# A change to a kernel

A Trainium2 kernel in Tile for eight cores. Each change is traced through the code before it is run; then its result is given, and at the end why.

## The inputs

From the reference program:

~~~python
kernel_name = 'mk_seq_postln_d1_jaxref_r4_fb3145'
~~~

The reference program's inputs, by name, type and shape, before any split over the cores:

~~~text
L0_attn_hidden_states: bfloat16 [8, 2048, 256]
L0_attn_in_proj_w: bfloat16 [1024, 256]
L0_attn_conv1d_w: bfloat16 [512, 4]
L0_attn_conv1d_b: bfloat16 [512]
L0_attn_x_proj_w: bfloat16 [48, 512]
L0_attn_dt_proj_w: bfloat16 [512, 16]
L0_attn_dt_proj_b: bfloat16 [512]
L0_attn_A_log: bfloat16 [512, 16]
L0_attn_D_param: bfloat16 [512]
L0_attn_out_proj_w: bfloat16 [256, 512]
L0_ffn_gate_w: bfloat16 [8, 256]
L0_ffn_ln_w: bfloat16 [256]
L0_ffn_ln_b: bfloat16 [256]
L0_ffn_fc1s: bfloat16 [8, 1024, 256]
L0_ffn_b1s: bfloat16 [8, 1024]
L0_ffn_fc2s: bfloat16 [8, 256, 1024]
L0_ffn_b2s: bfloat16 [8, 256]
~~~

## The kernel

This version passes the check below. Parts that the changes do not touch are left out, as marked.

~~~python
from concourse import mybir
import concourse.bass as bass
from concourse.libnrt import PhysicalAddress, get_dma_mask_from_physical, logical_to_physical_core_id
from concourse.masks import make_identity
from concourse.kernels.custom_comms.mesh import tile_mesh_allgather_device, tile_mesh_alltoall_device
F32 = mybir.dt.float32
BF = mybir.dt.bfloat16
I32 = mybir.dt.int32
AF = mybir.ActivationFunctionType
OP = mybir.AluOpType
AX = mybir.AxisListType
ET = mybir.EngineType
PSUM = bass.MemoryType.PSUM
DRAM = bass.MemoryType.DRAM
L, DM, DI, NS = 2048, 256, 512, 16
T = 1024
NCH = T // 128
NE, FF, CAP = 8, 1024, 32
KTOP = 2048.0
EPS = 1e-5
NTH = 7
BASE, SIZE = (0, 12), (12, 4)
GROUPS = [list(range(8))]
def input_shard_spec():
    return {"L0_attn_hidden_states": (("core_a", "core_b", "hbm"), None, None)}
def kernel(tc, ins, outs):
    nc = tc.nc
    I = {k[3:]: v for k, v in ins.items()}
    hid = I["attn_hidden_states"][0]
    with tc.tile_pool(name="const", bufs=1) as cp, tc.tile_pool(name="dram", bufs=1, space=DRAM) as dp:
        ident = cp.tile([128, 128], BF, name="ident")
        make_identity(nc, ident[:])
        xr = cp.tile([128, 16, 264], F32, name="xr")
        yb = cp.tile([128, 16, 256], BF, name="yb")
        st = cp.tile([128, 16, 2], F32, name="st")
        qv = cp.tile([128, 16, 8], F32, name="qv")
        sc = cp.tile([128, 16, 8], F32, name="sc")
        gsb = cp.tile([128, 8], F32, name="gsb")
        ones = cp.tile([128, 128], BF, name="ones")
        nc.vector.memset(ones[:], 1.0)
        mhalf = cp.tile([128, NCH], F32, name="mhalf")
        nc.gpsimd.memset(mhalf[:], -0.5)
        def rsqrt(out, v):
            n = out.shape[1]
            nc.gpsimd.tensor_scalar(out, v, EPS, None, OP.add)
            nc.gpsimd.tensor_tensor(out, out, mhalf[:, 0:n].unsqueeze(2), OP.pow)
        iot = cp.tile([128, CAP, 8], BF, name="iot")
        nc.gpsimd.iota(iot[:], [[1, CAP], [0, 8]], base=0, channel_multiplier=0, allow_small_or_imprecise_dtypes=True)
        tri = cp.tile([128, 128], BF, name="tri")
        nc.gpsimd.affine_select(tri[:], ones[:], pattern=[[1, 128]], compare_op=OP.is_gt, fill=0.0, base=0, channel_multiplier=-1)
        onef = cp.tile([128, 128], F32, name="onef")
        nc.gpsimd.memset(onef[:], 1.0)
        jt, j78, kt, th0, dt8 = (cp.tile([128, NTH], F32, name=k) for k in ("jt", "j78", "kt", "th0", "dt8"))
        for j in range(NTH):
            nc.gpsimd.memset(jt[:, j:j + 1], j + 1.0)
            nc.gpsimd.memset(j78[:, j:j + 1], (j + 1.0) * 7.0 / 8.0)
            nc.gpsimd.memset(kt[:, j:j + 1], 16384.0 - (KTOP if j < 4 else 2 * KTOP))
            nc.gpsimd.memset(th0[:, j:j + 1], 8.0 ** -(j + 1))
            nc.gpsimd.memset(dt8[:, j:j + 1], 8.0 ** -(j + 1) - (8.0 ** -(j + 2) if j < NTH - 1 else 0.0))
        fc1d = dp.tile([8, 128, 2, 1024], BF, name="fc1d")
        fc2d = dp.tile([8, 128, 8, 256], BF, name="fc2d")
        def ln1(h):
            sl = slice(h * NCH, (h + 1) * NCH)
            m, v = st[:, sl, 0:1], st[:, sl, 1:2]
            q, w1, q2, nb, q22, nb2 = (qv[:, sl, i:i + 1] for i in range(6))
            V = nc.vector
            B3 = [128, NCH, 8]
            lt = sc[:, sl, :]
            V.tensor_tensor(lt, gsb[:].unsqueeze(1).broadcast_to(B3), m.broadcast_to(B3), OP.mult)
            V.tensor_tensor(lt, xr[:, sl, 256:264], lt, OP.subtract)
            V.tensor_tensor(lt, lt, q.broadcast_to(B3), OP.mult)
            V.tensor_reduce(w1, lt, AX.X, OP.max)
            V.tensor_tensor(lt, lt, w1.broadcast_to(B3), OP.subtract)
            nc.scalar.activation(lt, lt, AF.Exp)
            V.tensor_reduce(w1, lt, AX.X, OP.add)
            V.reciprocal(w1, w1)
            V.tensor_tensor(lt, lt, w1.broadcast_to(B3), OP.mult)
            yield
            V.tensor_tensor(w1, q, q, OP.mult)
            V.tensor_tensor(w1, w1, v, OP.mult)
            rsqrt(w1, w1)
            yield
            yield
            yield
            V.tensor_tensor(q2, q, w1, OP.mult)
            V.scalar_tensor_tensor(nb, m, -1.0, q2, OP.mult, OP.mult)
            V.tensor_scalar(q22, q, 2.0, None, OP.mult)
            V.scalar_tensor_tensor(nb2, m, -1.0, q22, OP.mult, OP.mult)
            yield
            for c in range(h * NCH, (h + 1) * NCH):
                nc.scalar.activation(yb[:, c, :], xr[:, c, 0:256], AF.Identity, bias=qv[:, c, 3:4], scale=qv[:, c, 2:3])
                nc.scalar.activation(xr[:, c, 0:256], xr[:, c, 0:256], AF.Identity, bias=qv[:, c, 5:6], scale=qv[:, c, 4:5])
                yield
        with tc.tile_pool(name="mw", bufs=1) as mw, \
             tc.tile_pool(name="mm", bufs=2) as mm, \
             tc.tile_pool(name="mps", bufs=2, space=PSUM) as ps, \
             tc.tile_pool(name="yps", bufs=1, space=PSUM) as yps:
            winT = mw.tile([128, 2, 1024], BF, name="winT")
            nc.sync.dma_start_transpose(out=winT[:, :, 0:512], in_=I["attn_in_proj_w"][0:512, :])
            hTs = []
            for h in range(2):
                hT = mm.tile([128, 2, T], BF, name="hT")
                hTs.append(hT)
            nc.sync.dma_start_transpose(out=hTs[0][:], in_=hid[0:T, :])
            nc.sync.dma_start_transpose(out=winT[:, :, 512:1024], in_=I["attn_in_proj_w"][512:1024, :])
            xpT = mw.tile([128, 4, 48], BF, name="xpT")
            nc.sync.dma_start_transpose(out=xpT[:], in_=I["attn_x_proj_w"][:, :])
            wo = mw.tile([128, 4, 272], BF, name="wo")
            nc.sync.dma_start_transpose(out=wo[:, :, 0:256], in_=I["attn_out_proj_w"][:, :])
            nc.sync.dma_start_transpose(out=hTs[1][:], in_=hid[T:2 * T, :])
            cwb = mw.tile([128, 4, 4], BF, name="cwb")
            nc.scalar.dma_start(out=cwb[:], in_=I["attn_conv1d_w"].rearrange("(t p) k -> p t k", p=128))
            vb = mw.tile([128, 3, 4], BF, name="vb")
# ... lines 114 to 116 left out
            dtwn = mw.tile([128, 4, 16], BF, name="dtwn")
            nc.scalar.dma_start(out=dtwn[:], in_=I["attn_dt_proj_w"].rearrange("(t p) k -> p t k", p=128))
            alb = mw.tile([128, 4, 16], BF, name="alb")
            nc.scalar.dma_start(out=alb[:], in_=I["attn_A_log"].rearrange("(t p) k -> p t k", p=128))
            gwn = mw.tile([8, 256], BF, name="gwn")
            nc.scalar.dma_start(out=gwn[:], in_=I["ffn_gate_w"][:, :])
            won = mm.tile([128, 2, 1024], BF, name="wst", bufs=1)[:, :, 0:512]
            nc.scalar.dma_start(out=won, in_=I["attn_out_proj_w"].rearrange("(k p) d -> p k d", p=128))
            cwf = mw.tile([128, 4, 4], F32, name="cwf")
            nc.vector.tensor_copy(cwf[:], cwb[:])
            dgw = mw.tile([128, 4, 4, 128], BF, name="dgw")
            for d in range(4):
                for k in range(4):
                    nc.vector.tensor_scalar(dgw[:, d, k, :], ident[:], cwf[:, d, k:k + 1], None, OP.mult)
            vf = mw.tile([128, 3, 4], F32, name="vf")
            nc.vector.tensor_copy(vf[:], vb[:])
            negA = mw.tile([128, 4, 16], F32, name="negA")
            nc.scalar.activation(negA[:], alb[:], AF.Exp)
            nc.vector.tensor_scalar(negA[:], negA[:], -1.0, None, OP.mult)
            dgD = mw.tile([128, 4, 128], BF, name="dgD")
            dtwT = mw.tile([16, 512], BF, name="dtwT")
            gT = mw.tile([128, 2, 8], BF, name="gT")
            xcar = mw.tile([128, 4, 3], BF, name="xcar")
            hcar = mw.tile([128, 64], F32, name="hcar")
            crow = [dp.tile([16, T], BF, name=f"crow{h}") for h in range(2)]
            warm = ps.tile([128, 512], F32, name="warm", tag="misc")
            for i in range(28):
                nc.tensor.matmul(warm[:, 0:128], ident[:], ident[:], start=True, stop=True)
            def setup_small():
                tp = ps.tile([128, 512], BF, name="tp", tag="misc")
                for d in range(4):
                    nc.tensor.transpose(tp[0:16, d * 128:(d + 1) * 128], dtwn[:, d, :], ident[:])
                nc.vector.tensor_copy(dtwT[:], tp[0:16, 0:512])
            def setup_gate():
                for d in range(4):
                    nc.vector.tensor_scalar(dgD[:, d, :], ident[:], vf[:, 2, d:d + 1], None, OP.mult)
                tp = ps.tile([128, 512], BF, name="tp", tag="misc")
                for k in range(2):
                    nc.tensor.transpose(tp[:, k * 8:(k + 1) * 8], gwn[:, k * 128:(k + 1) * 128], ident[0:8, 0:8])
                nc.vector.tensor_copy(gT[:], tp[:, 0:16].rearrange("p (k e) -> p k e", k=2))
                tg = ps.tile([128, 512], F32, name="tg", tag="misc")
                for d in range(4):
                    for k in range(2):
                        nc.tensor.matmul(tg[:, d * 8:(d + 1) * 8], won[:, k, d * 128:(d + 1) * 128], gT[:, k, :], start=(k == 0), stop=(k == 1))
                for k in range(2):
                    nc.tensor.matmul(tg[:, 32:40], ones[:], gT[:, k, :], start=(k == 0), stop=(k == 1))
                nc.vector.tensor_copy(wo[:, :, 256:264], tg[:, 0:32].rearrange("p (k e) -> p k e", k=4))
                nc.vector.tensor_copy(gsb[:], tg[:, 32:40])
            S = {}
            def proj(h, fill, evac):
                if h == 0:
                    p = ps.tile([128, T], F32, name="bu")
                    for nb in range(2):
                        fill(p[:, nb * 512:(nb + 1) * 512], nb)
                    evac(p[:], slice(0, T))
                else:
                    for nb in range(2):
                        p = ps.tile([128, 512], F32, name="p", tag="misc")
                        fill(p[:], nb)
                        evac(p[:], slice(nb * 512, (nb + 1) * 512))
            def prologue(h):
                hT = hTs[h]
                direct = h == 0
                A = nc.scalar
                xpre = mm.tile([128, 4, T + 4], BF, name="xpre", bufs=1)
                if h == 0:
                    nc.vector.memset(xpre[:, :, 0:3], 0.0)
                else:
                    A.copy(xpre[:, :, 0:3], xcar[:])
                for et in range(4):
                    def fill(p, nb):
                        for k in range(2):
                            nc.tensor.matmul(p, winT[:, k, et * 128:(et + 1) * 128], hT[:, k, nb * 512:(nb + 1) * 512], start=(k == 0), stop=(k == 1))
                    def evac(p, sl):
                        o = xpre[:, et, 3 + sl.start:3 + sl.stop]
                        if h == 0 and et % 2 == 1:
                            nc.vector.tensor_copy(o, p)
                        else:
                            A.copy(o, p)
                    proj(h, fill, evac)
                    yield 7 + et
                if h == 0:
                    nc.vector.tensor_copy(xcar[:], xpre[:, :, T:T + 3])
                us, szs, deltas, xdts, dgB = [], [], [], [], []
                def do_conv(d):
                    u = mm.tile([128, T], BF, name="u", bufs=7)
                    us.append(u)
                    def fill(p, nb):
                        for k in range(4):
                            nc.tensor.matmul(p, dgw[:, d, k, :], xpre[:, d, k + nb * 512:k + nb * 512 + 512], start=(k == 0), stop=(k == 3))
                    def evac(p, sl):
                        A.activation(u[:, sl], p, AF.Silu if direct else AF.Identity, bias=vf[:, 0, d:d + 1])
                    proj(h, fill, evac)
                def do_z(d, silu):
                    sz = mm.tile([128, T], BF, name="sz", bufs=6)
                    szs.append(sz)
                    def fill(p, nb):
                        for k in range(2):
                            nc.tensor.matmul(p, winT[:, k, 512 + d * 128:512 + (d + 1) * 128], hT[:, k, nb * 512:(nb + 1) * 512], start=(k == 0), stop=(k == 1))
                    def evac(p, sl):
                        if silu:
                            A.activation(sz[:, sl], p, AF.Silu)
                        else:
                            A.copy(sz[:, sl], p)
                    proj(h if silu else 1, fill, evac)
                def silus(ts):
                    for t in ts:
                        A.activation(t[:], t[:], AF.Silu)
                if direct:
                    for d in range(4):
                        do_conv(d)
                    do_z(0, True)
                else:
                    for d in range(3):
                        do_conv(d)
                        yield (11, 13, 15)[d]
                    silus(us[0:2])
                    yield 18
                    do_conv(3)
                    yield 20
                    silus(us[2:4])
                    yield 24
                xd = mm.tile([48, T], BF, name="xd", bufs=1)
                def fill(p, nb):
                    for d in range(4):
                        nc.tensor.matmul(p[0:48, :], xpT[:, d, :], us[d][:, nb * 512:(nb + 1) * 512], start=(d == 0), stop=(d == 3))
                def evac(p, sl):
                    if h == 0:
                        for nb in range(2):
                            nc.vector.tensor_copy(xd[:, nb * 512:(nb + 1) * 512], p[0:48, nb * 512:(nb + 1) * 512])
                    else:
                        A.copy(xd[:, sl], p[0:48, :])
                proj(h, fill, evac)
                yield 25
                if h == 0:
                    setup_small()
                nc.sync.dma_start(out=crow[h][:], in_=xd[32:48, :])
                bt = mm.tile([128, NCH, 16, 2], BF, name="bt", bufs=2)
                p = ps.tile([128, 512], F32, name="p", tag="misc")
                for c in range(NCH):
                    for d in range(4):
                        nc.tensor.matmul(p[:, c * 16:(c + 1) * 16], us[d][:, c * 128:(c + 1) * 128], xpT[:, d, 16:32], start=(d == 0), stop=(d == 3))
                A.copy(bt[:], p[:, 0:NCH * 16].rearrange("p (c n) -> p c n", n=16).unsqueeze(3).broadcast_to([128, NCH, 16, 2]))
                yield 26
                def do_dt(d):
                    dl = mm.tile([128, T], F32, name="dl", bufs=6)
                    deltas.append(dl)
                    def fill(p, nb):
                        nc.tensor.matmul(p, dtwT[:, d * 128:(d + 1) * 128], xd[0:16, nb * 512:(nb + 1) * 512], start=True, stop=True)
                    def evac(p, sl):
                        A.activation(dl[:, sl], p, AF.Softplus if direct else AF.Identity, bias=vf[:, 1, d:d + 1])
                    proj(h, fill, evac)
                def do_xdt(d):
                    xdt = mm.tile([128, T], BF, name="xdt")
                    (nc.vector if h == 0 else nc.gpsimd).tensor_tensor(xdt[:], deltas[d][:], us[d][:], OP.mult)
                    xt = mm.tile([128, NCH, 128], BF, name="xt", bufs=6)
                    nc.sync.dma_start_transpose(out=xt[:], in_=xdt[:])
                    xdts.append(xt)
                def do_dgB(n):
                    t = mm.tile([128, NCH, 128], BF, name="dgB", bufs=17)
                    D4 = [128, NCH, 64, 2]
                    nc.vector.tensor_tensor(t[:].rearrange("p c (t i) -> p c t i", i=2), ident[:].rearrange("p (t i) -> p t i", i=2).unsqueeze(1).broadcast_to(D4), bt[:, :, n, :].unsqueeze(2).broadcast_to(D4), OP.mult)
                    dgB.append(t)
                S[h] = (us, szs, deltas, xdts, dgB, do_dgB)
                if direct:
                    do_z(1, True)
                    for d in range(4):
                        do_dt(d)
                        do_xdt(d)
                    yield 1
                    do_z(2, False)
                    yield 2
                    do_z(3, False)
                    yield 4
                    silus(szs[2:4])
                    yield 0
                else:
                    do_dt(0)
                    yield 27
                    do_dt(1)
                    yield 29
                    def plus(d):
                        for t in deltas[d:d + 2]:
                            A.activation(t[:], t[:], AF.Softplus)
                    plus(0)
                    yield 31
                    do_xdt(0)
                    yield 32
                    do_z(0, False)
                    yield 33
                    do_z(1, False)
                    yield 34
                    silus(szs[0:2])
                    yield 37
                    do_xdt(1)
                    do_dt(2)
                    yield 38
                    do_dt(3)
                    yield 40
                    plus(2)
                    yield 43
                    do_z(2, False)
                    yield 44
                    do_z(3, False)
                    yield 45
                    do_xdt(2)
                    yield 46
                    silus(szs[2:4])
                    yield 49
                    do_xdt(3)
            def outproj(h, ozs):
                hT = hTs[h]
                for c in range(NCH):
                    if h == 1 and c % 2 == 1:
                        p = ps.tile([128, T], F32, name="bu")
                    else:
                        p = ps.tile([128, 512], F32, name="p", tag="misc")
                    sl = slice(c * 128, (c + 1) * 128)
                    for k in range(2):
                        nc.tensor.matmul(p[:, k * 128:(k + 1) * 128], hT[:, k, sl], ident[:], start=(k == 0), stop=False)
                    for k in range(2):
                        nc.tensor.matmul(p[:, 256:264], hT[:, k, sl], gT[:, k, :], start=False, stop=False)
                    for d in range(4):
                        nc.tensor.matmul(p[:, 0:264], ozs[d][:, sl], wo[:, d, 0:264], start=False, stop=(d == 3))
                    cg = h * NCH + c
                    nc.scalar.copy(xr[:, cg, :], p[:, 0:264])
                    b6 = mm.tile([128, 6], F32, name="b6")
                    nc.vector.bn_stats(b6[:], p[:, 0:256])
                    nc.vector.bn_aggr(st[:, cg, :], b6[:])
                    if c % 4 == 3:
                        rsqrt(qv[:, cg - 3:cg + 1, 0:1], st[:, cg - 3:cg + 1, 1:2])
                    yield
                yield
                yield
            def stage_weights():
                for e in range(8):
                    s1 = mm.tile([128, 2, 1024], BF, name="wst", bufs=1)
                    nc.sync.dma_start_transpose(out=s1[:], in_=I["ffn_fc1s"][e])
                    yield
                    nc.sync.dma_start(out=fc1d[e], in_=s1[:])
                    yield
                    s2 = mm.tile([128, 8, 256], BF, name="wst", bufs=1)
                    nc.sync.dma_start_transpose(out=s2[:], in_=I["ffn_fc2s"][e])
                    yield
                    nc.sync.dma_start(out=fc2d[e], in_=s2[:])
                    yield
            OZ = [[], []]
            live = {}
            def feed(i):
                h, d, n = i // 64, i // 16 % 4, i % 16
                us, szs, deltas, xdts, dgB, do_dgB = S[h]
                cb = mm.tile([128, T], BF, name="cb", bufs=3)
                nc.sync.dma_start(out=cb[:], in_=crow[h][n:n + 1, :].partition_broadcast(128))
                dA = mm.tile([128, T], F32, name="dA", bufs=4)
                nc.scalar.activation(dA[:], deltas[d][:], AF.Exp, scale=negA[:, d, n:n + 1])
                live[i] = [cb, dA]
            def fill(i):
                h, d, n = i // 64, i // 16 % 4, i % 16
                xdts, dgB = S[h][3], S[h][4]
                bu = ps.tile([128, T], F32, name="bu")
                for c in range(NCH):
                    nc.tensor.matmul(bu[:, c * 128:(c + 1) * 128], xdts[d][:, c, :], dgB[n][:, c, :], start=True, stop=True)
                live[i].append(bu)
            def scan(i):
                h, j = i // 64, i % 64
                cb, dA, bu = live[i]
                hh = mm.tile([128, T], BF, name="hh", bufs=3)
                nc.vector.tensor_tensor_scan(hh[:], dA[:], bu[:], 0.0 if h == 0 else hcar[:, j:j + 1], OP.mult, OP.add)
                if h == 0:
                    nc.gpsimd.tensor_copy(hcar[:, j:j + 1], hh[:, T - 1:T])
                gg = mm.tile([128, T], BF, name="gg", bufs=3)
                nc.gpsimd.tensor_tensor(gg[:], hh[:], cb[:], OP.mult)
                live[i] = gg
            def gather_y(i):
                h, d, n = i // 64, i // 16 % 4, i % 16
                us, szs = S[h][0], S[h][1]
                if n == 0:
                    live["y"] = yps.tile([128, T], F32, name="y")
                y, gg = live["y"], live.pop(i)
                for nb in range(2):
                    nc.tensor.matmul(y[:, nb * 512:(nb + 1) * 512], ident[:], gg[:, nb * 512:(nb + 1) * 512], start=(n == 0), stop=False)
                if n == 15:
                    for nb in range(2):
                        nc.tensor.matmul(y[:, nb * 512:(nb + 1) * 512], dgD[:, d, :], us[d][:, nb * 512:(nb + 1) * 512], start=False, stop=True)
                    oz = mm.tile([128, T], BF, name="oz", bufs=4)
                    nc.vector.tensor_tensor(oz[:], szs[d][:], y[:], OP.mult)
                    OZ[h].append(oz)
            def step(g):
                if g is not None:
                    next(g, None)
            def tail0():
                yield from outproj(0, OZ[0])
                yield from ln1(0)
            with tc.manual_schedule(engines={ET.Activation, ET.PE, ET.DVE, ET.Pool, ET.SP}):
                pro0, pro1, wts, t0 = prologue(0), prologue(1), stage_weights(), tail0()
                while len(S) == 0 or len(S[0][3]) < 4:
                    next(pro0)
                S[0][5](0)
                S[0][5](1)
                feed(0)
                feed(1)
                fill(0)
                setup_gate()
                hold, hold0 = 6, 1
                for i in range(130):
                    if i + 2 < 16:
                        S[0][5](i + 2)
# ... lines 424 to 427 left out
                    if i + 1 < 128:
                        fill(i + 1)
                    if i < 128:
                        scan(i)
                    if i >= 2:
                        gather_y(i - 2)
                    if hold0 <= i:
                        hold0 = next(pro0, 999) or 0
                    if hold <= i:
                        hold = next(pro1, 999) or 0
                    if i >= 70:
                        step(t0)
                    if i % 4 == 3:
# ... lines 441 to 447 left out
        with tc.tile_pool(name="ew", bufs=1) as ew, \
             tc.tile_pool(name="em", bufs=2) as em, \
             tc.tile_pool(name="eps", bufs=1, space=PSUM) as ps:
            fc1 = [ew.tile([128, 2, 1024], BF, name=f"fc1_{e}") for e in range(8)]
            fc2 = [ew.tile([128, 8, 256], BF, name=f"fc2_{e}") for e in range(8)]
            loads = [(t[e], dr[e]) for e in range(8) for t, dr in ((fc1, fc1d), (fc2, fc2d))]
            for t, dr in loads[:2]:
                nc.sync.dma_start(out=t[:], in_=dr)
            l1 = ln1(1)
            next(l1)
            se = ew.tile([128, 8, 16], F32, name="se")
            nc.vector.tensor_copy(se[:], sc[:].rearrange("p c e -> p e c"))
            al = ew.tile([128, 8, 16], F32, name="al")
            tile_mesh_alltoall_device(tc, al[:], se[:], replica_groups=GROUPS)
            og = [ew.tile([128, 8, 1024], BF, name=f"og{i}") for i in range(2)]
            lwb = ew.tile([128, 2, 2], BF, name="lwb")
            with nc.allow_non_contiguous_dma(reason="small vectors"):
                nc.sync.dma_start(out=lwb[:, 0, :], in_=I["ffn_ln_w"].rearrange("(t p) -> p t", p=128))
                nc.sync.dma_start(out=lwb[:, 1, :], in_=I["ffn_ln_b"].rearrange("(t p) -> p t", p=128))
            lw = ew.tile([128, 2, 2], F32, name="lw")
            nc.gpsimd.tensor_copy(lw[:], lwb[:])
            b1n = ew.tile([64, 128], BF, name="b1n")
            nc.sync.dma_start(out=b1n[:], in_=I["ffn_b1s"].rearrange("e (k p) -> (e k) p", p=128))
            b1 = ew.tile([128, 64], F32, name="b1")
            tpb = ps.tile([128, 512], BF, name="tpb", tag="pz", bufs=3)
            nc.tensor.transpose(tpb[:, 0:64], b1n[:], ident[0:64, 0:64])
            nc.scalar.copy(b1[:], tpb[:, 0:64])
            b2 = ew.tile([128, 8, 256], BF, name="b2")
            scb = ew.tile([128, 16, 8], BF, name="scb")
            nc.gpsimd.tensor_copy(scb[:], sc[:])
            mark = dp.tile([2, 16], F32, name="mark")
            hold_loads = tc.manual_schedule(engines={ET.SP})
            hold_loads.__enter__()
            nc.sync.dma_start(out=mark[0:1, :], in_=al[0:1, 0, :])
            nc.sync.dma_start(out=b2[:], in_=I["ffn_b2s"].rearrange("e d -> (e d)").unsqueeze(0).partition_broadcast(128))
            for t, dr in loads[2:13]:
                nc.sync.dma_start(out=t[:], in_=dr)
            alf = al[:].rearrange("p r c -> p (r c)")
            lo = ew.tile([128, 1], F32, name="lo")
            wd = ew.tile([128, 1], F32, name="wd")
            gs = ew.tile([128, 1], F32, name="gs")
            base = ew.tile([128, NTH], F32, name="base")
            jks = [ew.tile([128, 128], BF, name=f"jk{j}") for j in range(NTH + 1)]
            ge = ew.tile([128, NTH], F32, name="ge")
# ... lines 492 to 494 left out
            for it in range(8):
                cn = em.tile([128, NTH], F32, name="cn")
                for j in range(4, NTH):
                    nc.scalar.activation(jks[j][:], alf, AF.Sign, bias=th[:, j:j + 1], scale=-1.0, accum_out=cn[:, j:j + 1])
                for j in range(4):
                    nc.vector.tensor_scalar(jks[j][:], alf, th[:, j:j + 1], 0.0, OP.is_lt, OP.add, accum_out=cn[:, j:j + 1])
                if it == 1:
                    nc.vector.tensor_scalar(wd[:], lo[:], 7.0 / 8.0, None, OP.mult)
                elif it > 1:
                    nc.vector.scalar_tensor_tensor(lo[:], gs[:], wd[:, 0:1], lo[:], OP.mult, OP.add)
                    nc.vector.tensor_scalar(wd[:], wd[:], 1.0 / 8.0, None, OP.mult)
                if 1 <= it < 7:
                    nc.vector.tensor_scalar(gs[:], wd[:], 1.0 / 8.0, None, OP.mult)
                    nc.vector.tensor_scalar(base[:], jt[:], gs[:, 0:1], lo[:, 0:1], OP.mult, OP.add)
                pc = ps.tile([128, NTH], F32, name="pc", tag="py", bufs=2)
                nc.tensor.matmul(pc[:], onef[:], cn[:], start=True, stop=True)
                if it == 0:
                    nc.vector.scalar_tensor_tensor(ge[:], pc[:], 1.0, kt[:], OP.mult, OP.is_le)
                    nc.vector.scalar_tensor_tensor(jks[NTH][:, 0:NTH], ge[:], 1.0, dt8[:], OP.mult, OP.mult, accum_out=lo[:])
                    th = em.tile([128, NTH], F32, name="th")
                    nc.vector.tensor_scalar(th[:], j78[:], lo[:, 0:1], lo[:, 0:1], OP.mult, OP.add)
                else:
                    nc.vector.scalar_tensor_tensor(ge[:], pc[:], 1.0, kt[:], OP.mult, OP.is_le, accum_out=gs[:])
                    if it < 7:
                        th = em.tile([128, NTH], F32, name="th")
# ... lines 520 to 527 left out
            tha = ew.tile([128, 8, 1], F32, name="tha")
# ... lines 529 to 533 left out
            mk = ew.tile([128, 16, 8], BF, name="mk")
            nc.vector.tensor_tensor(mk[:], sc[:], tha[:].rearrange("p e o -> p o e").broadcast_to([128, 16, 8]), OP.is_ge)
            pp = ps.tile([128, 256], F32, name="pp", tag="pz", bufs=3)
# ... lines 537 to 539 left out
            mxc = ew.tile([128, 1], F32, name="mxc")
            nc.vector.tensor_reduce(mxc[:], pp[:, 128:256], AX.X, OP.max)
            mxi = ew.tile([128, 1], I32, name="mxi")
            nc.vector.tensor_copy(mxi[:], mxc[:])
            warm = ps.tile([128, 512], F32, name="warm", tag="pf", bufs=3)
            for i in range(14):
                nc.tensor.matmul(warm[:, 0:128], ident[:], mkf, start=True, stop=True)
            pos = ew.tile([128, 16, 8], F32, name="pos")
            nc.vector.tensor_scalar(pos[:], mk[:], -1000.0, 1000.0, OP.mult, OP.add)
            nc.vector.tensor_tensor(pos[:], pos[:], pp[:, 0:128].rearrange("p (c e) -> p c e", e=8), OP.add)
            gl = ew.tile([128, 1], F32, name="gl")
            rz = ew.tile([128, 1], F32, name="rz")
            nc.gpsimd.tensor_copy(rz[:], mxc[:])
            s2 = ew.tile([128, 16, 2], F32, name="s2")
            rs = ew.tile([128, 16, 2], F32, name="rs")
            ohw = ew.tile([128, 2, 16, CAP, 8], BF, name="ohw")
            oh, wh = ohw[:, 0], ohw[:, 1]
            og = [t[:] for t in og] + [ohw[:].rearrange("p a c j e -> p (a c j e)").rearrange("p (r f) -> p r f", r=8)]
            def tables(out, slot):
                S4 = [128, 4, CAP, 8]
                pb = em.tile([128, 4, 8], BF, name="pb")
                nc.vector.tensor_copy(pb[:], slot)
                nc.vector.tensor_tensor(out, pb[:].unsqueeze(2).broadcast_to(S4), iot[:].unsqueeze(1).broadcast_to(S4), OP.is_equal)
            def weigh(out, hot, score):
                S4 = [128, 4, CAP, 8]
                nc.vector.tensor_tensor(out, hot, score.unsqueeze(2).broadcast_to(S4), OP.mult)
            def gather(rows, hot, xt, act, c2s):
                for c2 in c2s:
                    for k in range(2):
                        p = ps.tile([128, 2, CAP, 8], F32, name="pg", tag="pf" if act and k == 1 else "pz", bufs=3)
                        for cc in range(2):
                            c = c2 * 2 + cc
                            nc.tensor.matmul(p[:, cc].rearrange("p j e -> p (j e)"), rows[:, c, k * 128:(k + 1) * 128], hot[:, c].rearrange("p j e -> p (j e)"), start=True, stop=True)
                        o = xt[:, k, :, c2 * 2:c2 * 2 + 2, :].rearrange("p e c j -> p c j e")
                        if act and k == 1:
                            nc.scalar.activation(o, p[:], AF.Identity, bias=lw[:, 1, k:k + 1], scale=lw[:, 0, k:k + 1])
                        else:
                            nc.vector.tensor_scalar(o, p[:], lw[:, 0, k:k + 1], lw[:, 1, k:k + 1], OP.mult, OP.add)
            def flip(hot, wT):
                p = ps.tile([128, 8, 128], BF, name="pw", tag="pz", bufs=3)
                for e in range(8):
                    nc.tensor.transpose(p[:, e, :], hot[:, :, :, e].rearrange("p c j -> p (c j)"), ident[:])
                nc.vector.tensor_copy(wT, p[:])
            def up(e, xt, hx, f0, nf):
                n = hx.shape[2]
                p = ps.tile([128, 512], F32, name="pf", tag="pf", bufs=3)
                for f in range(f0, f0 + nf):
                    for k in range(2):
                        nc.tensor.matmul(p[:, (f - f0) * n:(f - f0 + 1) * n], fc1[e][:, k, f * 128:(f + 1) * 128], xt[:, k, e].rearrange("p c j -> p (c j)"), start=(k == 0), stop=(k == 1))
                for f in range(f0, f0 + nf):
                    nc.scalar.activation(hx[:, f, :], p[:, (f - f0) * n:(f - f0 + 1) * n], AF.Gelu_apprx_tanh, bias=b1[:, e * 8 + f:e * 8 + f + 1])
            def down(e, hx, ys):
                for s in range(ys.shape[1]):
                    p = ps.tile([128, 512], F32, name="py", tag="py", bufs=2)
                    for f in range(8):
                        nc.tensor.matmul(p[:, 0:256], hx[:, f, s * 128:(s + 1) * 128], fc2[e][:, f, :], start=(f == 0), stop=(f == 7))
                        if f % 4 == 3:
                            yield
                    nc.vector.tensor_tensor(ys[:, s, e, :], p[:, 0:256], b2[:, e, :], OP.add)
            def combine(c0, wT, ys, pair):
                pz = [ps.tile([128, 512], F32, name="pz", tag="pz", bufs=3) for _ in range(2)]
                for e in range(8):
                    for cc in (pair, pair + 1):
                        r = slice(cc * 32, (cc + 1) * 32)
                        nc.tensor.matmul(pz[cc - pair][:, 0:256], wT[r, e, :], ys[r, e, :], start=(e == 0), stop=(e == 7), tile_position=(cc * 32, 0))
                for cc in (pair, pair + 1):
                    row = xr[:, bass.ds(c0 + cc, 1), 0:256]
                    nc.vector.tensor_tensor(row, row, pz[cc - pair][:, 0:256].unsqueeze(1), OP.add)
            xts = [ew.tile([128, 2, 8, SIZE[g], CAP], BF, name=f"xt{g}") for g in range(2)]
            wTs = [ew.tile([128, SIZE[g] // 4, 8, 128], BF, name=f"wT{g}") for g in range(2)]
            yss = [ew.tile([128, SIZE[g] // 4, 8, 256], BF, name=f"ys{g}") for g in range(2)]
            def experts():
                with tc.manual_schedule(engines={ET.PE, ET.Activation, ET.DVE}):
# ... lines 613 to 623 left out
                    for u in range(17):
# ... lines 625 to 628 left out
                        if u < 16:
                            g, e = divmod(u, 8)
                            hxs[u] = em.tile([128, 8, SIZE[g] * CAP], BF, name="hx")
# ... lines 632 to 666 left out
            def spill(c0):
# ... lines 668 to 675 left out
                for e in range(8):
                    hx = em.tile([128, 8, 4 * CAP], BF, name="hx")
# ... lines 678 to 683 left out
            def to_first(cc, recv, dst, src):
                for arm in tc.SwitchCoreId([ET.Pool], n=128):
                    r = arm.logical % 8
                    first = logical_to_physical_core_id(arm.logical - r)
                    pa = PhysicalAddress.from_phys(first)
                    cc.remote_dma(dst[:, r, :], src, remote_sem=recv, pid=pa.pnc, routing_id=pa.rid,
                                  dma_engine_mask=get_dma_mask_from_physical(arm.pa.phys, first))
                    if r == 0:
                        n = sum(bin(get_dma_mask_from_physical(logical_to_physical_core_id(arm.logical + q), first)).count("1") for q in range(8))
                        cc.wait_inc(recv, n, acquire=[dst])
            def slots(k):
                return tc.collective(replica_groups=GROUPS, shared_outs=og if k == 6 else og[0:1], sems=k, stream="out", alternate_barrier_sems=True)
            def moments(c0):
                for c in (c0, c0 + 1):
                    b6 = em.tile([128, 6], F32, name="b6")
                    nc.vector.bn_stats(b6[:], xr[:, c, 0:256])
                    nc.vector.bn_aggr(s2[:, c, :], b6[:])
                rsqrt(rs[:, c0:c0 + 2, 0:1], s2[:, c0:c0 + 2, 1:2])
            def finish(c0, dst, cc, recv, early):
                r2, n2 = rs[:, c0:c0 + 2, 0:1], rs[:, c0:c0 + 2, 1:2]
                nc.vector.scalar_tensor_tensor(n2, s2[:, c0:c0 + 2, 0:1], -1.0, r2, OP.mult, OP.mult)
                ob = em.tile([128, 2, 256], BF, name="ob", bufs=3)
                nc.vector.tensor_scalar(ob[:, 0, :], xr[:, c0, 0:256], r2[:, 0], n2[:, 0], OP.mult, OP.add)
                if early:
                    nc.gpsimd.tensor_scalar(ob[:, 1, :], xr[:, c0 + 1, 0:256], r2[:, 1], n2[:, 1], OP.mult, OP.add)
                else:
                    nc.scalar.activation(ob[:, 1, :], xr[:, c0 + 1, 0:256], AF.Identity, bias=n2[:, 1], scale=r2[:, 1])
                to_first(cc, recv, dst, ob[:].rearrange("p c d -> p (c d)"))
                for r in range(8):
                    nc.sync.dma_start(out=outs[0][r, c0 * 128:(c0 + 2) * 128, :].rearrange("(c p) d -> p c d", p=128), in_=dst[:, r, :].rearrange("p (c d) -> p c d", d=256))
            pos2 = ew.tile([128, 16, 8], F32, name="pos2")
# ... lines 715 to 728 left out
~~~

## The check

Each version is built for the chip and then run in the instruction-level simulator with its race detector on. The run must end, and the outputs must be finite and agree with the reference within bounds. A version can fail by a data race, a semaphore race, a deadlock, NaN or inf, wrong values, a read of memory that it has not written, or a refusal by the build. The simulator fills memory that was never written with NaN and refuses most reads of bytes that still belong to an earlier tile. Tile gives a tile its slot at its first write; tiles of one tag take their slots in the order in which the code first writes them, while other ready work may be reordered; a deadlock over slots is found when the kernel is built.

## Change 1, to the kernel above

~~~diff
--- before.py
+++ after.py
@@ -125,7 +125,7 @@
             cwf = mw.tile([128, 4, 4], F32, name="cwf")
             nc.vector.tensor_copy(cwf[:], cwb[:])
             dgw = mw.tile([128, 4, 4, 128], BF, name="dgw")
-            for d in range(4):
+            for d in range(1, 4):
                 for k in range(4):
                     nc.vector.tensor_scalar(dgw[:, d, k, :], ident[:], cwf[:, d, k:k + 1], None, OP.mult)
             vf = mw.tile([128, 3, 4], F32, name="vf")
@@ -139,17 +139,20 @@
             xcar = mw.tile([128, 4, 3], BF, name="xcar")
             hcar = mw.tile([128, 64], F32, name="hcar")
             crow = [dp.tile([16, T], BF, name=f"crow{h}") for h in range(2)]
-            warm = ps.tile([128, 512], F32, name="warm", tag="misc")
-            for i in range(28):
-                nc.tensor.matmul(warm[:, 0:128], ident[:], ident[:], start=True, stop=True)
+            def warm_up():
+                warm = ps.tile([128, 512], F32, name="warm", tag="misc")
+                for i in range(40):
+                    nc.tensor.matmul(warm[:, 0:128], ident[:], ident[:], start=True, stop=True)
             def setup_small():
                 tp = ps.tile([128, 512], BF, name="tp", tag="misc")
                 for d in range(4):
                     nc.tensor.transpose(tp[0:16, d * 128:(d + 1) * 128], dtwn[:, d, :], ident[:])
                 nc.vector.tensor_copy(dtwT[:], tp[0:16, 0:512])
             def setup_gate():
+                for k in range(4):
+                    nc.gpsimd.tensor_scalar(dgw[:, 0, k, :], ident[:], cwf[:, 0, k:k + 1], None, OP.mult)
                 for d in range(4):
-                    nc.vector.tensor_scalar(dgD[:, d, :], ident[:], vf[:, 2, d:d + 1], None, OP.mult)
+                    nc.gpsimd.tensor_scalar(dgD[:, d, :], ident[:], vf[:, 2, d:d + 1], None, OP.mult)
                 tp = ps.tile([128, 512], BF, name="tp", tag="misc")
                 for k in range(2):
                     nc.tensor.transpose(tp[:, k * 8:(k + 1) * 8], gwn[:, k * 128:(k + 1) * 128], ident[0:8, 0:8])
@@ -163,8 +166,8 @@
                 nc.vector.tensor_copy(wo[:, :, 256:264], tg[:, 0:32].rearrange("p (k e) -> p k e", k=4))
                 nc.vector.tensor_copy(gsb[:], tg[:, 32:40])
             S = {}
-            def proj(h, fill, evac):
-                if h == 0:
+            def proj(wide, fill, evac):
+                if wide:
                     p = ps.tile([128, T], F32, name="bu")
                     for nb in range(2):
                         fill(p[:, nb * 512:(nb + 1) * 512], nb)
@@ -188,13 +191,10 @@
                         for k in range(2):
                             nc.tensor.matmul(p, winT[:, k, et * 128:(et + 1) * 128], hT[:, k, nb * 512:(nb + 1) * 512], start=(k == 0), stop=(k == 1))
                     def evac(p, sl):
-                        o = xpre[:, et, 3 + sl.start:3 + sl.stop]
-                        if h == 0 and et % 2 == 1:
-                            nc.vector.tensor_copy(o, p)
-                        else:
-                            A.copy(o, p)
-                    proj(h, fill, evac)
-                    yield 7 + et
+                        A.copy(xpre[:, et, 3 + sl.start:3 + sl.stop], p)
+                    proj(direct, fill, evac)
+                    if not direct:
+                        yield 27 + et
                 if h == 0:
                     nc.vector.tensor_copy(xcar[:], xpre[:, :, T:T + 3])
                 us, szs, deltas, xdts, dgB = [], [], [], [], []
@@ -206,36 +206,44 @@
                             nc.tensor.matmul(p, dgw[:, d, k, :], xpre[:, d, k + nb * 512:k + nb * 512 + 512], start=(k == 0), stop=(k == 3))
                     def evac(p, sl):
                         A.activation(u[:, sl], p, AF.Silu if direct else AF.Identity, bias=vf[:, 0, d:d + 1])
-                    proj(h, fill, evac)
-                def do_z(d, silu):
+                    proj(direct, fill, evac)
+                def conv_by_taps(d):
+                    u = mm.tile([128, T], BF, name="u", bufs=7)
+                    us.append(u)
+                    acc = mm.tile([128, T], F32, name="dA", bufs=4)
+                    nc.vector.tensor_scalar(acc[:], xpre[:, d, 0:T], cwf[:, d, 0:1], vf[:, 0, d:d + 1], OP.mult, OP.add)
+                    for k in range(1, 4):
+                        nc.vector.scalar_tensor_tensor(acc[:], xpre[:, d, k:k + T], cwf[:, d, k:k + 1], acc[:], OP.mult, OP.add)
+                    return u, acc
+                def do_z(d):
                     sz = mm.tile([128, T], BF, name="sz", bufs=6)
                     szs.append(sz)
                     def fill(p, nb):
                         for k in range(2):
                             nc.tensor.matmul(p, winT[:, k, 512 + d * 128:512 + (d + 1) * 128], hT[:, k, nb * 512:(nb + 1) * 512], start=(k == 0), stop=(k == 1))
                     def evac(p, sl):
-                        if silu:
-                            A.activation(sz[:, sl], p, AF.Silu)
-                        else:
-                            A.copy(sz[:, sl], p)
-                    proj(h if silu else 1, fill, evac)
+                        A.copy(sz[:, sl], p)
+                    proj(False, fill, evac)
                 def silus(ts):
                     for t in ts:
                         A.activation(t[:], t[:], AF.Silu)
                 if direct:
-                    for d in range(4):
+                    setup_small()
+                    u, acc = conv_by_taps(0)
+                    for d in range(1, 4):
                         do_conv(d)
-                    do_z(0, True)
+                        if d == 1:
+                            A.activation(u[:], acc[:], AF.Silu)
                 else:
                     for d in range(3):
                         do_conv(d)
-                        yield (11, 13, 15)[d]
+                        yield (31, 32, 34)[d]
                     silus(us[0:2])
-                    yield 18
+                    yield 36
                     do_conv(3)
-                    yield 20
+                    yield 38
                     silus(us[2:4])
-                    yield 24
+                    yield 41
                 xd = mm.tile([48, T], BF, name="xd", bufs=1)
                 def fill(p, nb):
                     for d in range(4):
@@ -246,10 +254,9 @@
                             nc.vector.tensor_copy(xd[:, nb * 512:(nb + 1) * 512], p[0:48, nb * 512:(nb + 1) * 512])
                     else:
                         A.copy(xd[:, sl], p[0:48, :])
-                proj(h, fill, evac)
-                yield 25
-                if h == 0:
-                    setup_small()
+                proj(direct, fill, evac)
+                if not direct:
+                    yield 42
                 nc.sync.dma_start(out=crow[h][:], in_=xd[32:48, :])
                 bt = mm.tile([128, NCH, 16, 2], BF, name="bt", bufs=2)
                 p = ps.tile([128, 512], F32, name="p", tag="misc")
@@ -257,20 +264,28 @@
                     for d in range(4):
                         nc.tensor.matmul(p[:, c * 16:(c + 1) * 16], us[d][:, c * 128:(c + 1) * 128], xpT[:, d, 16:32], start=(d == 0), stop=(d == 3))
                 A.copy(bt[:], p[:, 0:NCH * 16].rearrange("p (c n) -> p c n", n=16).unsqueeze(3).broadcast_to([128, NCH, 16, 2]))
-                yield 26
-                def do_dt(d):
+                if not direct:
+                    yield 43
+                def do_dt(d, now=False):
                     dl = mm.tile([128, T], F32, name="dl", bufs=6)
                     deltas.append(dl)
                     def fill(p, nb):
                         nc.tensor.matmul(p, dtwT[:, d * 128:(d + 1) * 128], xd[0:16, nb * 512:(nb + 1) * 512], start=True, stop=True)
                     def evac(p, sl):
-                        A.activation(dl[:, sl], p, AF.Softplus if direct else AF.Identity, bias=vf[:, 1, d:d + 1])
-                    proj(h, fill, evac)
+                        A.activation(dl[:, sl], p, AF.Softplus if now else AF.Identity, bias=vf[:, 1, d:d + 1])
+                    proj(now, fill, evac)
                 def do_xdt(d):
                     xdt = mm.tile([128, T], BF, name="xdt")
-                    (nc.vector if h == 0 else nc.gpsimd).tensor_tensor(xdt[:], deltas[d][:], us[d][:], OP.mult)
+                    first = direct and d == 0
+                    (nc.vector if first else nc.gpsimd).tensor_tensor(xdt[:], deltas[d][:], us[d][:], OP.mult)
                     xt = mm.tile([128, NCH, 128], BF, name="xt", bufs=6)
-                    nc.sync.dma_start_transpose(out=xt[:], in_=xdt[:])
+                    if first:
+                        tp = ps.tile([128, NCH, 128], BF, name="tp", tag="misc")
+                        for c in range(NCH):
+                            nc.tensor.transpose(tp[:, c, :], xdt[:, c * 128:(c + 1) * 128], ident[:])
+                        nc.vector.tensor_copy(xt[:], tp[:])
+                    else:
+                        nc.sync.dma_start_transpose(out=xt[:], in_=xdt[:])
                     xdts.append(xt)
                 def do_dgB(n):
                     t = mm.tile([128, NCH, 128], BF, name="dgB", bufs=17)
@@ -278,52 +293,76 @@
                     nc.vector.tensor_tensor(t[:].rearrange("p c (t i) -> p c t i", i=2), ident[:].rearrange("p (t i) -> p t i", i=2).unsqueeze(1).broadcast_to(D4), bt[:, :, n, :].unsqueeze(2).broadcast_to(D4), OP.mult)
                     dgB.append(t)
                 S[h] = (us, szs, deltas, xdts, dgB, do_dgB)
+                def plus(ds):
+                    for d in ds:
+                        A.activation(deltas[d][:], deltas[d][:], AF.Softplus)
                 if direct:
-                    do_z(1, True)
-                    for d in range(4):
-                        do_dt(d)
-                        do_xdt(d)
+                    do_dt(0, True)
+                    do_dgB(0)
+                    do_xdt(0)
+                    do_dgB(1)
                     yield 1
-                    do_z(2, False)
+                    do_dt(1)
                     yield 2
-                    do_z(3, False)
-                    yield 4
+                    setup_gate()
+                    yield 3
+                    plus([1])
+                    yield 5
+                    do_xdt(1)
+                    yield 6
+                    do_z(0)
+                    yield 7
+                    do_z(1)
+                    yield 9
+                    silus(szs[0:2])
+                    yield 12
+                    do_dt(2)
+                    yield 13
+                    do_dt(3)
+                    yield 15
+                    plus([2, 3])
+                    yield 18
+                    do_xdt(2)
+                    yield 19
+                    do_xdt(3)
+                    yield 20
+                    do_z(2)
+                    yield 21
+                    do_z(3)
+                    yield 23
                     silus(szs[2:4])
-                    yield 0
                 else:
                     do_dt(0)
-                    yield 27
+                    yield 44
                     do_dt(1)
-                    yield 29
-                    def plus(d):
-                        for t in deltas[d:d + 2]:
-                            A.activation(t[:], t[:], AF.Softplus)
-                    plus(0)
-                    yield 31
+                    yield 46
+                    plus([0, 1])
+                    yield 49
                     do_xdt(0)
-                    yield 32
-                    do_z(0, False)
-                    yield 33
-                    do_z(1, False)
-                    yield 34
+                    yield 50
+                    do_xdt(1)
+                    yield 51
+                    do_z(0)
+                    yield 52
+                    do_z(1)
+                    yield 54
                     silus(szs[0:2])
-                    yield 37
-                    do_xdt(1)
+                    yield 56
                     do_dt(2)
-                    yield 38
+                    yield 57
                     do_dt(3)
-                    yield 40
-                    plus(2)
-                    yield 43
-                    do_z(2, False)
-                    yield 44
-                    do_z(3, False)
-                    yield 45
+                    yield 59
+                    plus([2, 3])
+                    yield 62
                     do_xdt(2)
-                    yield 46
+                    yield 63
+                    do_xdt(3)
+                    yield 65
+                    do_z(2)
+                    yield 66
+                    do_z(3)
+                    yield 68
                     silus(szs[2:4])
-                    yield 49
-                    do_xdt(3)
             def outproj(h, ozs):
                 hT = hTs[h]
                 for c in range(NCH):
@@ -409,15 +448,12 @@
                 yield from ln1(0)
             with tc.manual_schedule(engines={ET.Activation, ET.PE, ET.DVE, ET.Pool, ET.SP}):
                 pro0, pro1, wts, t0 = prologue(0), prologue(1), stage_weights(), tail0()
-                while len(S) == 0 or len(S[0][3]) < 4:
-                    next(pro0)
-                S[0][5](0)
-                S[0][5](1)
+                warm_up()
+                hold0 = next(pro0)
                 feed(0)
                 feed(1)
                 fill(0)
-                setup_gate()
-                hold, hold0 = 6, 1
+                hold = 26
                 for i in range(130):
                     if i + 2 < 16:
                         S[0][5](i + 2)
@@ -432,9 +468,9 @@
                     if i >= 2:
                         gather_y(i - 2)
                     if hold0 <= i:
-                        hold0 = next(pro0, 999) or 0
+                        hold0 = next(pro0, 999)
                     if hold <= i:
-                        hold = next(pro1, 999) or 0
+                        hold = next(pro1, 999)
                     if i >= 70:
                         step(t0)
                     if i % 4 == 3:
~~~

### Trace

1. The diff, hunk by hunk.
- `dgw`: `range(1, 4)`, so the early DVE loop leaves `dgw[:, 0]` unwritten.
- `warm_up()`: same "misc" PSUM tile, 40 matmuls, now called inside `manual_schedule`.
- `setup_gate`: Pool writes `dgw[:, 0, k, :]` and `dgD`.
- `proj(wide, …)`: chooses between "bu" (two banks) and "misc" (one bank).
- xpre evacuation: ACT only, and half 0 no longer yields there.
- `conv_by_taps`: a "u" tile and an F32 `acc` under tag "dA". `do_z` always uses "misc" and a plain copy. `setup_small` moves before the convolutions.
- `do_dt(d, now)`. `do_xdt` for half 0, d=0 transposes on PE through a "misc" tile `tp`; the others go through Pool and a DMA transpose.
- The step lists of both generators get new yields, and `plus` is defined for both halves.
- Main loop: one `next(pro0)`, `hold = 26`, no `or 0`.

2. Is `dgw[:, 0]` written before a read? Half 0 reads `dgw` in `do_conv(d)` for d = 1, 2, 3 only; d=0 goes by taps. Half 1 reads it in `do_conv(0)`. Trips of pro0: the first `next` returns 1; i=0 skips; i=1 runs `do_dt(1)` and returns 2; i=2 runs `setup_gate` and returns 3. Trips of pro1: i=26 to 29 run et 0 to 3 (returning 27, 28, 29, 30), and i=30 runs `do_conv(0)`. The write is traced 28 trips earlier under the same tile, so the dependency is recorded. `dgD` is first read by `gather_y(15)` at i=17, also after i=2.

3. Are the new Pool operands legal? `ident`, `cwf`, `vf`, `dgw` and `dgD` are all SBUF. The F32 [128,1] scalar is a form that `finish` already gives Pool. Pool's `xdt` product reads `deltas` and `us`, also SBUF. Every touch of PSUM in the changed code is by PE, ACT or DVE; the Trainium skill's "PSUM — Partial Sum Buffer" bars Pool from PSUM, and nothing here needs it.

4. Does the tap convolution compute the same value? `xpre` holds three zeros at columns 0 to 2 and the data from 3. Tap k reads `xpre[:, d, k:k + T]`, and the PE form reads `k + nb * 512` for 512 columns: the same windows. The first op is x·w0 + bias, later ones x·wk + acc, then Silu into `u`. The last window, k=3, ends at 1027 of width 1028. The sum is in F32 with F32 weights converted from the bf16 ones, so values agree to rounding.

5. Can `us[0]` be read before it is written? ACT's order is evacuation of conv 1, `A.activation(u[:], acc[:])`, then evacuation of 2 and 3. The `xd` matmuls come after in the code, so they depend on that write. DVE produces `acc` after `xpre` d=0, and needs nothing from ACT beyond the `xpre` copies; the earlier `dtwT` copy is DVE's own, and its PE transposes need only `dtwn` and `ident`. There is no cycle. Since `us[1]` is written before `us[0]`, slots come in that order; seven slots hold the first seven tiles regardless.

6. Slots of the rotating tags with the new schedule.
- "u", 7: the eighth is half 1's `do_conv(3)` at i=36. `us[0]` was last read at i=17 and `us[1]` at i=33.
- "dl", 6: half 1 takes the fifth and sixth at i=43 and 44; the seventh comes at i=56, after `deltas[0]` of half 0 served its last feed, item 15. The eighth at i=57 follows feeds through 31.
- "sz", 6: half 1 does z0, z1 at 51, 52; z2 at 65 follows `oz` of d=0 at i=17, and z3 at 66 follows i=33.
- "xt", 6: half 1 at 49, 50, then 62 and 63; the first two tiles of half 0 were last filled by items 15 and 31.
- "dA", 4: `acc` is released by the Silu before `feed(0)`.
- `xpre` and `xd`, one slot each: half 1's `xpre` at i=26 follows all of half 0's convolutions; its `xd` at i=41 follows half 0's `do_dt(3)` at i=12 or 13.
Every release is traced before the write that needs it, so engines in code order can progress.

7. Is everything ready when the scans want it? Half 0: item 16 needs `deltas[1]`, given Softplus at i=3, and `xdts[1]`, made at i=5. Item 32 needs `plus([2, 3])` at i=15 and `do_xdt(2)` at 18; `do_xdt(3)` follows at 19. `szs[0]` has its Silu at i=9, before i=17; `szs[2]` at i=23, before i=49. Half 1: `deltas[0]` is ready at i=46 and `xdts[0]` at 49 for item 64; d=1 at 50 for item 80; d=2 and 3 at 62, 63 for items 96 and 112. The last Silus run at i=68, before the first `gather_y` that ends d=2, at i=113. The feed call itself is among the lines left out; with three "cb" slots it can lead only by a few items.

8. When does `S[1]` exist? At i=43, formerly near 26. The lines left out near 424 presumably build half 1's `dgB`. With 17 slots and 16 held by half 0, the second tile of half 1 cannot have a slot until `fill(48)`, traced at i=47. An earlier use of `S[1]` is not shown, and the verdict does not rest on one.

9. Does the PSUM arithmetic hold? `tp` is [128, 8, 128] bf16, 1024 elements or 2048 bytes: exactly one bank. "bu" 2×2 banks, "misc" 2×1, "y" 2: eight. The bf16 transposes have unit step and even counts on aligned starts, so their paired writes land as addressed. `xd` uses "bu" in half 0, and its evacuation's two 512-column slices of `p` fit the 1024-wide tile. Each `do_dt(1..3)` of half 0 takes 512-wide "misc" tiles, evacuated one by one.

10. Is `won` safe against `stage_weights`, which shares tag "wst" with one slot? `won` is last read in `setup_gate` at i=2; the printed condition `if i % 4 == 3` first holds at i=3. The order is tight but right, and `gT`, `gsb` and `wo[:, :, 256:264]` are wanted only from i=70.

11. Does the loop's control change harm anything? Before its first yield half 0 appends `dgB` 0 and 1, `xdts[0]` and `deltas[0]`, which is what `feed(0)`, `feed(1)` and `fill(0)` use; i=0 then appends `dgB` 2, so list indices match n. All later yields are positive and rising, so dropping `or 0` changes nothing: 999 still marks the end. `OZ[0]` is full at i=65, before `tail0` starts at 70.

12. Weighing. No unordered, unwritten or illegal access was found. The riskiest new access is half 1's read of `dgw[:, 0]`, closed by `setup_gate` at i=2 against `do_conv(0)` at i=30; next comes `won`, closed at i=2 against i=3. What remains is the hidden use of `S[1]`. The forecast is a pass.

Verdict before the run: it passes the check (chance of passing: 87 in 100).

### Result

The version passed the check.

## Why change 1 passed

A near version read memory that it had not written, or went out of bounds:

~~~text
concourse.bass_interp.WorkerFailure: Worker process crashed during simulation: 1 (exit code 1), 2 (exit code 1), 3 (exit code 1), 4 (exit code 1), 5 (exit code 1), 6 (exit code 1), 7 (exit code 1), 8 (exit code 1)
Worker 1 raised RuntimeError: Attempt to read data for sbuf tensor dgw_201 (id: 35) accessed memory that's uninitialized
(The other workers' errors are in this exception's `raised`, and on stderr.)
~~~

From that version to this one:

~~~diff
--- before.py
+++ after.py
@@ -150,4 +150,6 @@
                 nc.vector.tensor_copy(dtwT[:], tp[0:16, 0:512])
             def setup_gate():
+                for k in range(4):
+                    nc.gpsimd.tensor_scalar(dgw[:, 0, k, :], ident[:], cwf[:, 0, k:k + 1], None, OP.mult)
                 for d in range(4):
                     nc.gpsimd.tensor_scalar(dgD[:, d, :], ident[:], vf[:, 2, d:d + 1], None, OP.mult)
~~~

The change takes d=0 out of the early loop (`for d in range(1, 4)`), because half 0 now convolves d=0 with `conv_by_taps`, which reads `cwf` and not `dgw`. Half 1 still runs `do_conv(0)`, whose matmuls take `dgw[:, d, k, :]` with d=0. That slice would have no writer but for the two lines in `setup_gate`: `for k in range(4):` and `nc.gpsimd.tensor_scalar(dgw[:, 0, k, :], ident[:], cwf[:, 0, k:k + 1], None, OP.mult)`.

The order is right as well. pro0 reaches `setup_gate()` at i=2. pro1 starts at i=26, spends four trips on the `et` loop and reaches `do_conv(0)` at i=30. The write is therefore traced first, and Tile orders PE's read after Pool's write.

The near version differs only by lacking those two lines, and its message names `dgw_201` as read while uninitialized. The message does not name the slice or the instruction; the slice follows from the code: d = 1 to 3 are still written early, and the two lines that remove the fault write only `dgw[:, 0]`, whose one printed reader is half 1's `do_conv(0)`. In the kernel before the change, `for d in range(4)` protected this read.

The deciding rule comes from the check and the message: a plain matmul's read of bytes that nothing has written is refused.

The trace in hindsight. Step 2 decided it: it asked who writes `dgw[:, 0]`, found half 1's `do_conv(0)` at i=30 as the only reader and `setup_gate` at i=2 as the writer, 28 trips earlier. That is the fault of the near version, and step 12 ranked this access as the riskiest.

Step 8 guessed that the lines left out build half 1's `dgB`, and step 10 that staging hangs on `if i % 4 == 3`; both bodies are unprinted. The pass settles, for the simulator, that no earlier use of `S[1]` fails and that `won` and the staging tiles of tag "wst" do not clash. No run on a chip is shown.

To carry over. When one user of a shared weight tile is rewritten and part of the tile's initialisation is dropped, list every remaining reader of that slice, here the other half's generator, and find a writer that the code traces earlier.
